# Start-up reordering of the cross-attention prologue: first weight and bias loads, PE warm-up length, and the order of the bias products against the first transposes and projections

A Trainium2 kernel in raw Bass, reviewed for correctness before it was run.

## The reference

~~~python
import numpy as np
import jax
import jax.numpy as jnp
def _softmax(x, axis=-1):
    return jax.nn.softmax(x, axis=axis)
def _gelu(x):
    return jax.nn.gelu(x, approximate=True)
def _silu(x):
    return jax.nn.silu(x)
def _sigmoid(x):
    return jax.nn.sigmoid(x)
def _layernorm(x, axis=-1, eps=1e-05):
    m = jnp.mean(x, axis=axis, keepdims=True)
    v = jnp.var(x, axis=axis, keepdims=True)
    return (x - m) / jnp.sqrt(v + eps)
def _scatter_add(tgt, idx, src, axis=0):
    return tgt.at[idx].add(src)
def _segment_sum(src, seg, n):
    return jax.ops.segment_sum(src, seg, n)
kernel_name = 'mk_perceiver_d1_seqx_r4_c2b384'
def setup_inputs(seed: int=0):
    np.random.seed(seed)
    _w = jnp.asarray
    def _rec_inputs():
        import jax
        import jax.numpy as jnp
        _rk = jax.random.key(seed)
        x = -0.0003929 + 0.9999 * jax.random.normal(jax.random.fold_in(_rk, 1), (32, 32, 256), jnp.float32)
        _lenS = 32 - jax.random.randint(jax.random.fold_in(_rk, 7), (32,), 0, max(1, 32 // 4) + 1, jnp.int32)
        _lenS2 = 257 - jax.random.randint(jax.random.fold_in(_rk, 8), (32,), 0, max(1, 257 // 4) + 1, jnp.int32)
        _ctx_1024P = jax.random.normal(jax.random.fold_in(_rk, 11), (32, 16, 256), jnp.float32)
        _ctx_1024c = jax.random.dirichlet(jax.random.fold_in(_rk, 511), 0.3 * jnp.ones((16,), jnp.float32), (32, 257))
        _ctx_1024t = jnp.einsum('bsk,bkd->bsd', _ctx_1024c, _ctx_1024P)
        _ctx_1024t = _ctx_1024t * jax.lax.rsqrt(jnp.mean(jnp.square(_ctx_1024t)) + 1e-12) * 0.953939
        ctx_1024 = 2.81802e-05 + 1.00001 * (_ctx_1024t + 0.3 * jax.random.normal(jax.random.fold_in(_rk, 611), (32, 257, 256), jnp.float32))
        return (x, ctx_1024)
    x, ctx_1024 = _rec_inputs()
    def _L0_xattn_setup():
        import jax, jax.numpy as jnp
        import numpy as np
        B, S, D = (8, 512, 256)
        def _xavier(key, shape):
            fan_in, fan_out = (shape[1], shape[0])
            limit = float(np.sqrt(6.0 / (fan_in + fan_out)))
            return jax.random.uniform(key, shape, jnp.float32, -limit, limit)
        key = jax.random.key(seed)
        ks = jax.random.split(key, 6)
        return {'Q': jax.random.normal(ks[0], (B, S, D), jnp.float32), 'K': jax.random.normal(ks[1], (B, S, D), jnp.float32), 'V': jax.random.normal(ks[2], (B, S, D), jnp.float32), 'Wq': _xavier(ks[3], (D, D)), 'bq': jnp.zeros((D,), jnp.float32), 'Wk': _xavier(ks[4], (D, D)), 'bk': jnp.zeros((D,), jnp.float32), 'Wv': _xavier(ks[5], (D, D)), 'bv': jnp.zeros((D,), jnp.float32)}
    _L0_xattn_all = _L0_xattn_setup()
    _L0_xattn_in = {k: v for k, v in _L0_xattn_all.items() if k in ('Wq', 'bq', 'Wk', 'bk', 'Wv', 'bv')}
    del _L0_xattn_all
    def _L0_attn_setup():
        import math
        import jax, jax.numpy as jnp
        import numpy as np
        B, T, D_MODEL = (4, 512, 256)
        H, HD = (16, 64)
        NF = 128
        EPS = 1e-06
        INV_SQRT_NF = 1.0 / math.sqrt(NF)
        def make_orf(key, head_dim, n_features, dtype=jnp.float32):
            n_blocks = math.ceil(n_features / head_dim)
            keys = jax.random.split(key, n_blocks)
            blocks = []
            for k in keys:
                g = jax.random.normal(k, (head_dim, head_dim), dtype)
                qm, _ = jnp.linalg.qr(g)
                blocks.append(qm)
            W = jnp.concatenate(blocks, axis=1)[:, :n_features]
            return W * jnp.asarray(math.sqrt(head_dim), dtype)
        def _favor_plus(x, W):
            sq = 0.5 * jnp.sum(x * x, axis=-1, keepdims=True)
            return jnp.exp(x @ W - sq) * INV_SQRT_NF
        def _causal_linear_attention(qp, kp, v):
            Bb, Hh = (qp.shape[0], qp.shape[1])
            def step(carry, qkv):
                S, z = carry
                q_t, k_t, v_t = qkv
                S = S + jnp.einsum('bhd,bhe->bhde', k_t, v_t)
                z = z + k_t
                num = jnp.einsum('bhd,bhde->bhe', q_t, S)
                den = jnp.einsum('bhd,bhd->bh', q_t, z) + EPS
                return ((S, z), num / den[..., None])
            S0 = jnp.zeros((Bb, Hh, NF, HD), qp.dtype)
            z0 = jnp.zeros((Bb, Hh, NF), qp.dtype)
            xs = (jnp.moveaxis(qp, 2, 0), jnp.moveaxis(kp, 2, 0), jnp.moveaxis(v, 2, 0))
            _, ys = jax.lax.scan(step, (S0, z0), xs)
            return jnp.moveaxis(ys, 0, 2)
        key = jax.random.key(seed)
        k0, k1, k2, k3, k4, k5 = jax.random.split(key, 6)
        s = 1.0 / math.sqrt(D_MODEL)
        x = jax.random.normal(k0, (B, T, D_MODEL), jnp.float32)
        Wq = jax.random.uniform(k1, (D_MODEL, H * HD), jnp.float32, -s, s)
        Wk = jax.random.uniform(k2, (D_MODEL, H * HD), jnp.float32, -s, s)
        Wv = jax.random.uniform(k3, (D_MODEL, H * HD), jnp.float32, -s, s)
        Wo = jax.random.uniform(k4, (H * HD, D_MODEL), jnp.float32, -s, s)
        W_feat = make_orf(k5, HD, NF)
        return {'x': x, 'Wq': Wq, 'Wk': Wk, 'Wv': Wv, 'Wo': Wo, 'W_feat': W_feat}
    _L0_attn_all = _L0_attn_setup()
    _L0_attn_in = {k: v for k, v in _L0_attn_all.items() if k in ('Wq', 'Wk', 'Wv', 'Wo', 'W_feat')}
    del _L0_attn_all
    def _L0_ffn_setup():
        import jax, jax.numpy as jnp
        import numpy as np
        EMBED_DIM = 256
        HIDDEN = 4 * EMBED_DIM
        BATCH, SEQ = (4, 1024)
        EPS = 1e-05
        def _quant_weight(w):
            s = jnp.clip(jnp.mean(jnp.abs(w)), EPS, None)
            wq = jnp.clip(jnp.round(w / s), -1.0, 1.0) * s
            return w + jax.lax.stop_gradient(wq - w)
        def _quant_act(x):
            scale = 127.0 / jnp.clip(jnp.max(jnp.abs(x), axis=-1, keepdims=True), EPS, None)
            xq = jnp.clip(jnp.round(x * scale), -128.0, 127.0) / scale
            return x + jax.lax.stop_gradient(xq - x)
        def _bitlinear(x, w):
            return jnp.einsum('bsi,oi->bso', _quant_act(x), _quant_weight(w))
        key = jax.random.key(seed)
        k1, k2, k3 = jax.random.split(key, 3)
        x = jax.random.normal(k1, (BATCH, SEQ, EMBED_DIM), dtype=jnp.float32)
        w1 = jax.random.normal(k2, (HIDDEN, EMBED_DIM), dtype=jnp.float32) * (1.0 / np.sqrt(EMBED_DIM))
        w2 = jax.random.normal(k3, (EMBED_DIM, HIDDEN), dtype=jnp.float32) * (1.0 / np.sqrt(HIDDEN))
        return {'x': x, 'w1': w1, 'w2': w2}
    _L0_ffn_all = _L0_ffn_setup()
    _L0_ffn_in = {k: v for k, v in _L0_ffn_all.items() if k in ('w1', 'w2')}
    del _L0_ffn_all
    return {'x': x, 'ctx_1024': ctx_1024, 'L0_xattn_Wq': _L0_xattn_in['Wq'], 'L0_xattn_bq': _L0_xattn_in['bq'], 'L0_xattn_Wk': _L0_xattn_in['Wk'], 'L0_xattn_bk': _L0_xattn_in['bk'], 'L0_xattn_Wv': _L0_xattn_in['Wv'], 'L0_xattn_bv': _L0_xattn_in['bv'], 'L0_attn_Wq': _L0_attn_in['Wq'], 'L0_attn_Wk': _L0_attn_in['Wk'], 'L0_attn_Wv': _L0_attn_in['Wv'], 'L0_attn_Wo': _L0_attn_in['Wo'], 'L0_attn_W_feat': _L0_attn_in['W_feat'], 'L0_ffn_w1': _L0_ffn_in['w1'], 'L0_ffn_w2': _L0_ffn_in['w2']}
def reference(x, ctx_1024, L0_xattn_Wq, L0_xattn_bq, L0_xattn_Wk, L0_xattn_bk, L0_xattn_Wv, L0_xattn_bv, L0_attn_Wq, L0_attn_Wk, L0_attn_Wv, L0_attn_Wo, L0_attn_W_feat, L0_ffn_w1, L0_ffn_w2):
    import jax
    import jax.numpy as jnp
    def _L0_xattn_ref(Q, K, V, Wq, bq, Wk, bk, Wv, bv):
        import jax, jax.numpy as jnp
        import numpy as np
        B, S, D = (8, 512, 256)
        def _xavier(key, shape):
            fan_in, fan_out = (shape[1], shape[0])
            limit = float(np.sqrt(6.0 / (fan_in + fan_out)))
            return jax.random.uniform(key, shape, jnp.float32, -limit, limit)
        q = jnp.einsum('bsd,ed->bse', Q, Wq) + bq
        k = jnp.einsum('bsd,ed->bse', K, Wk) + bk
        v = jnp.einsum('bsd,ed->bse', V, Wv) + bv
        attw = jnp.einsum('bqd,bkd->bqk', q, k)
        attw = jax.nn.softmax(attw, axis=-1)
        final = jnp.einsum('bqk,bkd->bqd', attw, v)
        return final
    def _L0_attn_ref(x, Wq, Wk, Wv, Wo, W_feat):
        import math
        import jax, jax.numpy as jnp
        import numpy as np
        B, T, D_MODEL = (4, 512, 256)
        H, HD = (16, 64)
        NF = 128
        EPS = 1e-06
        INV_SQRT_NF = 1.0 / math.sqrt(NF)
        def make_orf(key, head_dim, n_features, dtype=jnp.float32):
            n_blocks = math.ceil(n_features / head_dim)
            keys = jax.random.split(key, n_blocks)
            blocks = []
            for k in keys:
                g = jax.random.normal(k, (head_dim, head_dim), dtype)
                qm, _ = jnp.linalg.qr(g)
                blocks.append(qm)
            W = jnp.concatenate(blocks, axis=1)[:, :n_features]
            return W * jnp.asarray(math.sqrt(head_dim), dtype)
        def _favor_plus(x, W):
            sq = 0.5 * jnp.sum(x * x, axis=-1, keepdims=True)
            return jnp.exp(x @ W - sq) * INV_SQRT_NF
        def _causal_linear_attention(qp, kp, v):
            Bb, Hh = (qp.shape[0], qp.shape[1])
            def step(carry, qkv):
                S, z = carry
                q_t, k_t, v_t = qkv
                S = S + jnp.einsum('bhd,bhe->bhde', k_t, v_t)
                z = z + k_t
                num = jnp.einsum('bhd,bhde->bhe', q_t, S)
                den = jnp.einsum('bhd,bhd->bh', q_t, z) + EPS
                return ((S, z), num / den[..., None])
            S0 = jnp.zeros((Bb, Hh, NF, HD), qp.dtype)
            z0 = jnp.zeros((Bb, Hh, NF), qp.dtype)
            xs = (jnp.moveaxis(qp, 2, 0), jnp.moveaxis(kp, 2, 0), jnp.moveaxis(v, 2, 0))
            _, ys = jax.lax.scan(step, (S0, z0), xs)
            return jnp.moveaxis(ys, 0, 2)
        Bb, Tt, _ = x.shape
        def heads(W):
            return (x @ W).reshape(Bb, Tt, H, HD).transpose(0, 2, 1, 3)
        q, k, v = (heads(Wq), heads(Wk), heads(Wv))
        qp = _favor_plus(q, W_feat)
        kp = _favor_plus(k, W_feat)
        y = _causal_linear_attention(qp, kp, v)
        y = y.transpose(0, 2, 1, 3).reshape(Bb, Tt, H * HD)
        return y @ Wo
    def _L0_ffn_ref(x, w1, w2):
        import jax, jax.numpy as jnp
        import numpy as np
        EMBED_DIM = 256
        HIDDEN = 4 * EMBED_DIM
        BATCH, SEQ = (4, 1024)
        EPS = 1e-05
        def _quant_weight(w):
            s = jnp.clip(jnp.mean(jnp.abs(w)), EPS, None)
            wq = jnp.clip(jnp.round(w / s), -1.0, 1.0) * s
            return w + jax.lax.stop_gradient(wq - w)
        def _quant_act(x):
            scale = 127.0 / jnp.clip(jnp.max(jnp.abs(x), axis=-1, keepdims=True), EPS, None)
            xq = jnp.clip(jnp.round(x * scale), -128.0, 127.0) / scale
            return x + jax.lax.stop_gradient(xq - x)
        def _bitlinear(x, w):
            return jnp.einsum('bsi,oi->bso', _quant_act(x), _quant_weight(w))
        h = jax.nn.gelu(_bitlinear(x, w1), approximate=False)
        return _bitlinear(h, w2)
    x = x + _L0_xattn_ref(_layernorm(x, axis=-1), ctx_1024, ctx_1024, L0_xattn_Wq, L0_xattn_bq, L0_xattn_Wk, L0_xattn_bk, L0_xattn_Wv, L0_xattn_bv)
    x = x + _L0_attn_ref(_layernorm(x, axis=-1), L0_attn_Wq, L0_attn_Wk, L0_attn_Wv, L0_attn_Wo, L0_attn_W_feat)
    x = x + _L0_ffn_ref(_layernorm(x, axis=-1), L0_ffn_w1, L0_ffn_w2)
    return x
_drawn_inputs = setup_inputs
def setup_inputs(seed=0):
    import zlib
    import numpy as np
    out = dict(_drawn_inputs(seed))
    spreads = {'L0_xattn_bq': (0.0, 0.1), 'L0_xattn_bk': (0.0, 0.1), 'L0_xattn_bv': (0.0, 0.1)}
    factors = {}
    for name, (base, spread) in spreads.items():
        noise = np.random.default_rng([zlib.crc32(name.encode()), seed]).standard_normal(out[name].shape)
        drawn = base * np.exp(spread * noise) if base else spread * noise
        out[name] = jnp.asarray(drawn.astype(out[name].dtype))
    for name, factor in factors.items():
        out[name] = (out[name] * factor).astype(out[name].dtype)
    return out
~~~

## The kernel before

This version passed the check below.

Parts that the change does not touch are left out, as marked.

~~~python
from contextlib import ExitStack
import concourse.bass as bass
import numpy as np
from concourse import mybir
F32 = mybir.dt.float32
F32R = mybir.dt.float32r
BF16 = mybir.dt.bfloat16
ALU = mybir.AluOpType
ACT = mybir.ActivationFunctionType
AX = mybir.AxisListType
P = 128
B, T, D = 32, 32, 256
L = 257
NG = B * T // P
BG = P // T
PT = 2 * T
DC = D // P
H, HD, NF = 16, 64, 128
E = H * HD
HALF_E = E // 2
PAIRS = H // 2
STEPS = 2 * PAIRS
HALF = NG // 2
TOK = HALF * P
VW = HD + 1
HID = 4 * D
HC = HID // P
LN_EPS, DEN_EPS, Q_EPS = 1e-5, 1e-6, 1e-5
ROUND = 12582912.0
CB = 3
def build(nc, x, ctx, ctxT, xWq, bq, xWk, bk, xWvT, bv, aWq, aWk, aWv, aWo, Wf, w1T, w2T,
          ident_d, mask_d, seq_d, out):
    with ExitStack() as stack:
        def sem(name):
            return stack.enter_context(nc.semaphore(name))
        def bank(name, shape, dt=F32):
            return stack.enter_context(nc.psum_tensor(name, shape, dt))
# ... lines 38 to 52 left out
        w2q = keep.take("w2q", [P, HC, D], BF16)
        ident = keep.take("ident", [P, P])
        identb = keep.take("identb", [P, P], BF16)
        mask = keep.take("mask", [P, PT])
# ... lines 57 to 72 left out
        rden = keep.take("rden", [P, 2, 2 * HALF])
        bqk = keep.take("bqk", [P, 4, DC])
        v_aug = Region(keep.at)
        keep_v = v_aug
# ... lines 77 to 102 left out
        xwq = z.take("xwq", [P, DC, D])
        xwk = z.take("xwk", [P, DC, D])
        xwv = z.take("xwv", [P, DC, D])
        bvb = z.take("bvb", [P, D])
# ... lines 107 to 152 left out
        ld_cl = [sem(f"ld_cl{i}") for i in range(3)]
        ld_m, ld_bq, ld_bk, ld_ident, ld_bv = (sem(n) for n in ("ld_m", "ld_bq", "ld_bk", "ld_ident", "ld_bv"))
        ld_c, ld_wv, ld_xwv, ld_w1, ld_w2, ld_qk, ld_wo = (
            sem(n) for n in ("ld_consts", "ld_wv", "ld_xwv", "ld_w1", "ld_w2",
# ... lines 157 to 160 left out
        dve_step = sem("dve_step")
        setup_pool, setup_dve = sem("setup_pool"), sem("setup_dve")
        m_mm, m_h, m_l = sem("m_mm"), sem("m_h"), sem("m_l")
        u_mm, u_cp, v1_mm, v1_cp, id_cp = (sem(n) for n in ("u_mm", "u_cp", "v1_mm", "v1_cp", "id_cp"))
        res_b = sem("res_b")
        wv_h, wv_l = sem("wv_h"), sem("wv_l")
        split1, w_sum, w_bc, w_scale, w_half, w_low, w_quant = (
            sem(n) for n in ("split1", "w_sum", "w_bc", "w_scale", "w_half", "w_low", "w_quant"))
        ln_var = [sem(f"ln_var{i}") for i in range(3)]
        ln_rstd = [sem(f"ln_rstd{i}") for i in range(3)]
        ln_out = [sem(f"ln_out{i}") for i in range(3)]
        t_sum = sem("t_sum")
        xT_mm, xT_h, xT_l = sem("xT_mm"), sem("xT_h"), sem("xT_l")
        qk_mm, qk_cp = sem("qk_mm"), sem("qk_cp")
        sc_mm, sc_bias, sc_exp = sem("sc_mm"), sem("sc_bias"), sem("sc_exp")
        pT_mm, pT_cp = sem("pT_mm"), sem("pT_cp")
        av_mm, av_cp, avT_mm, avT_h, avT_l = (sem(n) for n in ("av_mm", "av_cp", "avT_mm", "avT_h", "avT_l"))
        wv_mm, x1_cp = sem("wv_mm"), sem("x1_cp")
        nT_mm, nT_h, nT_l = sem("nT_mm"), sem("nT_h"), sem("nT_l")
        v_mm, v_cp = sem("v_mm"), sem("v_cp")
        w_split, wo_split = sem("w_split"), sem("wo_split")
        a_mm = sem("a_mm")
        x_h, x_l = sem("x_h"), sem("x_l")
        sq_f, sq_h, sq_l = sem("sq_f"), sem("sq_h"), sem("sq_l")
        f_mm, f_exp = sem("f_mm"), sem("f_exp")
        s_mm, s_mask = sem("s_mm"), sem("s_mask")
        n_mm, n_den, n_rden, n_y = (sem(n) for n in ("n_mm", "n_den", "n_rden", "n_y"))
        out_scale = [sem(f"out_scale{i}") for i in range(2)]
        yT_mm, yT_a, yT_d, o_mm, x2_cp = (sem(n) for n in ("yT_mm", "yT_a", "yT_d", "o_mm", "x2_cp"))
        a_scale, ar_r, aq_r, aqT_mm, aqT_cp = (sem(n) for n in ("a_scale", "ar_r", "aq_r", "aqT_mm", "aqT_cp"))
        h_mm, h_act, h_scale, hr_r, hq_r, hqT_mm, hqT_cp, f2_mm, fin_r = (
            sem(n) for n in ("h_mm", "h_act", "h_scale", "hr_r", "hq_r", "hqT_mm", "hqT_cp", "f2_mm", "fin_r"))
        block = stack.enter_context(nc.Block())
        @block.sync
        def _(sp):
            def load_ctx(g):
                if g >= CB:
                    sp.wait_ge(sc_mm, g - CB + 1)
                sp.dma_start(cT[g % CB][:], ctxT[:, BG * g:BG * (g + 1), :].rearrange(
                    "(c p) b k -> p c b k", p=P)).then_inc(ld_cT[g % CB], 16)
                if g >= CB:
                    sp.wait_ge(av_mm, g - CB + 1)
                sp.dma_start(cn[g % CB][:], ctx[BG * g:BG * (g + 1), 0:2 * P, :].rearrange(
                    "b (p c) d -> p b c d", c=2)).then_inc(ld_cn[g % CB], 16)
            def load_pair(p):
                for t, w in enumerate((aWq, aWk)):
                    sp.dma_start(wp_raw[:, t], w.rearrange("(c p) n -> p c n", p=P)[:, :, p * P:(p + 1) * P]
                                 ).then_inc(ld_qk, 16)
            def load_x(n, g0, g1):
                sp.dma_start(res[:, g0:g1, :], x.rearrange("(g p) d -> p g d", p=P)[:, g0:g1, :]).then_inc(ld_x[n], 16)
            load_x(0, 0, 2)
            sp.dma_start(xwk[:], xWk.rearrange("(c p) d -> p c d", p=P)).then_inc(ld_m, 16)
            load_x(1, 2, 4)
            load_ctx(0)
            sp.dma_start(cT[1][:], ctxT[:, BG:2 * BG, :].rearrange("(c p) b k -> p c b k", p=P)).then_inc(ld_cT[1], 16)
            load_x(2, 4, NG)
            sp.dma_start(cn[1][:], ctx[BG:2 * BG, 0:2 * P, :].rearrange("b (p c) d -> p b c d", c=2)
                         ).then_inc(ld_cn[1], 16)
            sp.dma_start(cT[2][:], ctxT[:, 2 * BG:3 * BG, :].rearrange("(c p) b k -> p c b k", p=P)
                         ).then_inc(ld_cT[2], 16)
            sp.dma_start(cn[2][:], ctx[2 * BG:3 * BG, 0:2 * P, :].rearrange("b (p c) d -> p b c d", c=2)
                         ).then_inc(ld_cn[2], 16)
            sp.dma_start(wv_raw[:], aWv.rearrange("(c p) n -> p c n", p=P)).then_inc(ld_wv, 16)
            for g in range(3, NG):
                if g == NG - 2:
                    load_pair(0)
                    sp.dma_start(mask[:], mask_d).then_inc(ld_c, 16)
                    sp.dma_start(feat[0:HD, :], Wf).then_inc(ld_c, 16)
                    sp.dma_start(feat[HD:P, :], Wf).then_inc(ld_c, 16)
                load_ctx(g)
                if g in (3, 4):
                    for b in range(BG):
                        load_last(sp, b, 2 * g - 4, 4 * g - 8)
            sp.wait_ge(av_cp, NG)
            sp.dma_start(w1_raw[:], w1T.rearrange("(c p) n -> p c n", p=P)).then_inc(ld_w1, 16)
            sp.dma_start(w2_raw[:], w2T.rearrange("(c p) n -> p c n", p=P)).then_inc(ld_w2, 16)
            sp.dma_start(wo[:], aWo.rearrange("(c p) n -> p c n", p=P)).then_inc(ld_wo, 16)
            for p in range(1, PAIRS):
                sp.wait_ge(w_split, p * 2)
                load_pair(p)
            outv = out.rearrange("(g p) d -> g p d", p=P)
            for g in range(NG):
                sp.wait_ge(fin_r, g + 1)
                sp.dma_start(outv[g], fin[g % 2][:]).then_inc(stored[g % 2], 16)
            for s in stored:
                sp.wait_ge(s, 16 * NG // 2)
        @block.gpsimd
        def _(pool):
            nc.gpsimd.memset(ones[:], 1.0).then_inc(setup_pool, 1)
            nc.gpsimd.memset(va[:, :, :, HD:VW], 1.0).then_inc(setup_pool, 1)
            def x_rstd(j):
                pool.wait_ge(ln_var[0], j + 1)
                nc.gpsimd.tensor_tensor(lnr[:, 0, 2 * j:2 * j + 2], lnv[:, 0, 2 * j:2 * j + 2],
                                        mh[:, 0:2], ALU.pow).then_inc(ln_rstd[0], 1)
            def add_bias(g):
                pool.wait_ge(ln_out[0], g + 1)
                if g == 0:
                    pool.wait_ge(ld_bv, 16)
                nc.gpsimd.tensor_tensor(res[:, g, :], res[:, g, :], bvb[:], ALU.add).then_inc(res_b, 1)
            def rstd(n, g):
                pool.wait_ge(ln_var[n], g + 1)
                nc.gpsimd.tensor_tensor(lnr[:, n, g:g + 1], lnv[:, n, g:g + 1], mh[:, 0:1],
# ... lines 263 to 351 left out
        def _(act):
# ... lines 353 to 360 left out
            def qk(j):
                at = (j % 2) * 2 * P
                for m in range(DC):
                    act.wait_ge(qk_mm, 2 * j + m + 1 if j < 2 else 2 * j + 2)
                    if j == 0 and m == 0:
                        act.wait_ge(u_cp, 1)
                    nc.scalar.activation(qkT[j // 2][:, m, at:at + 2 * P], qk_bank(j, m), ACT.Identity,
                                         bias=bqk[:, 2, m:m + 1]).then_inc(qk_cp, 1)
            def exp(g):
                act.wait_ge(sc_bias, g + 1)
                if g >= 2:
                    act.wait_ge(pT_mm, g - 1)
                    act.wait_ge(av_cp, g - 1)
                nc.scalar.activation(prob[g % 2][:, 0:L], b1[:, 0:L], ACT.Exp, bias=sm[:, 2, g:g + 1],
                                     accum_out=sm[:, 3, g:g + 1]).then_inc(sc_exp, 1)
            def pTc(g):
                act.wait_ge(pT_mm, g + 1)
                if g >= 1:
                    act.wait_ge(av_mm, g)
                copy(pT[:], b3[:, 0:2 * P]).then_inc(pT_cp, 1)
            def avT(g):
                act.wait_ge(avT_mm, g + 1)
                if g >= 1:
                    act.wait_ge(wv_mm, g)
                copy(avT_hi[:], b4[:, D:2 * D]).then_inc(avT_h, 1)
            def nT(g):
                act.wait_ge(nT_mm, g + 1)
                copy(nT_hi[:, :, g * P:(g + 1) * P], b3[:, D:2 * D]).then_inc(nT_h, 1)
            def vcopy(g, hh):
                act.wait_ge(v_mm, 2 * g + hh + 1)
                if g == 0:
                    act.wait_ge(setup_pool, 2)
                copy(va[:, g, hh * 8:hh * 8 + 8, 0:HD], (b2[:], b6)[hh].rearrange("p (h d) -> p h d", d=HD)
                     ).then_inc(v_cp, 1)
            def weight_sum(n, raw, junk_out, load):
                act.wait_ge(load, 16)
                nc.scalar.activation(junk_out, raw, ACT.Abs, accum_out=wsum[:, n:n + 1]).then_inc(w_sum, 1)
            def squares(s, *ts):
                for t in ts or (0, 1):
                    act.wait_ge(a_mm, s * 2 + 1 + t)
                    if s >= 2:
                        act.wait_ge(sq_l, 2 * (s - 2) + t + 1)
                        act.wait_ge(f_mm, 4 * (s - 2) + 2 * t + 2)
                    nc.scalar.activation(sq[s % 2][t][:], proj_bank(s, t), ACT.Square).then_inc(sq_f, 1)
                    nc.scalar.activation(sq_hi[s % 2][t][:], proj_bank(s, t), ACT.Square).then_inc(sq_h, 1)
            def split_wv(hh):
                if hh == 0:
                    act.wait_ge(ld_wv, 16)
                cols = slice(HALF_E * hh, HALF_E * (hh + 1))
                copy(wv_hi[:, :, cols], wv_raw[:, :, cols]).then_inc(wv_h, 1)
            act.dma_start(xwq[:], xWq.rearrange("(c p) d -> p c d", p=P)).then_inc(ld_m, 16)
            act.dma_start(bqk[:, 0, :], bq).then_inc(ld_bq, 16)
            act.dma_start(ident[:], ident_d).then_inc(ld_ident, 16)
            act.dma_start(bqk[:, 1, :], bk).then_inc(ld_bk, 16)
            act.dma_start(xwv[:], xWvT.rearrange("(c p) d -> p c d", p=P)).then_inc(ld_xwv, 16)
            for b in range(BG):
                load_last(act, b, 0, 2)
            act.dma_start(bvb[:], bv.rearrange("(a d) -> a d", a=1).broadcast_to([P, D])).then_inc(ld_bv, 16)
            act.wait_ge(m_mm, 1)
            copy(m_hi[:], b4.rearrange("p (c d) -> p c d", c=DC)).then_inc(m_h, 1)
            xT(0)
            qk(0)
            xT(1)
            for i in range(NG + 3):
                if i == NG + 1:
                    squares(0, 0)
                if 0 <= i - 1 < NG:
                    avT(i - 1)
                if 0 <= i - 2 < NG:
                    nT(i - 2)
                if i < NG:
                    exp(i)
                if i == 0:
                    qk(1)
                if 0 <= i - 3 < NG:
                    vcopy(i - 3, 0)
                if i < NG:
                    pTc(i)
                if i == 2:
                    split_wv(0)
                    split_wv(1)
                if i == 2 or i == 4:
                    xT((i + 2) // 2)
                if i == 3 or i == 5:
                    qk((i + 1) // 2)
                if i == NG + 1:
                    squares(0, 1)
                if 0 <= i - 3 < NG:
                    vcopy(i - 3, 1)
            def features(s):
                if s >= 2:
                    act.wait_ge(s_mm, s - 1)
                for t in range(2):
                    for a in range(2):
                        act.wait_ge(f_mm, 4 * s + 2 * t + a + 1)
                        nc.scalar.activation(phi[s % 2][t][a][:], (b2, b3)[a][:], ACT.Exp).then_inc(f_exp, 1)
            for i in range(1, STEPS + 1):
                if i < STEPS:
                    squares(i)
                features(i - 1)
                if i == 1:
                    weight_sum(0, w1_raw[:], w1q[:], ld_w1)
                if i == 2:
                    weight_sum(1, w2_raw[:], w2q[:], ld_w2)
# ... lines 465 to 513 left out
        def _(dve):
# ... lines 515 to 522 left out
            def settle():
                dve.wait_ge(dve_step, count[0])
            def stats(n, g0, g1):
                for g in range(g0, g1):
                    mark(nc.vector.bn_stats(lns[:, n, g, :], res[:, g, :]))
                settle()
                for g in range(g0, g1):
                    mark(nc.vector.bn_aggr(lnm[:, n, g, :], lns[:, n, g, :]))
                settle()
                nc.vector.tensor_scalar(lnv[:, n, g0:g1], lnm[:, n, g0:g1, 1], LN_EPS, None,
                                        ALU.add).then_inc(ln_var[n], 1)
            def normalise(dst, n, g):
                dve.wait_ge(ln_rstd[n], g // 2 + 1 if n == 0 else g + 1)
                return nc.vector.tensor_scalar(dst, res[:, g, :], lnm[:, n, g, 0:1], lnr[:, n, g:g + 1],
                                               ALU.subtract, ALU.mult)
            def x_norm(g):
                if g >= HALF:
                    dve.wait_ge(xT_mm, (g - HALF) // 2 + 1)
                    dve.wait_ge(t_sum, g - HALF + 1)
                normalise(xn[:, g % HALF, :], 0, g).then_inc(ln_out[0], 1)
            def xT(j):
                dve.wait_ge(xT_h, j + 1)
                if j >= 2:
                    dve.wait_ge(qk_mm, 2 * j - 2)
                at = slice((j % 2) * 2 * P, (j % 2 + 1) * 2 * P)
                nc.vector.tensor_tensor(xT_lo[:, :, at], b5.rearrange("p (c n) -> p c n", c=DC),
                                        xT_hi[:, :, at].bitcast(F32), ALU.subtract).then_inc(xT_l, 1)
            def t_dot(g):
                dve.wait_ge(ln_out[0], g + 1)
                dve.wait_ge(xT_mm, g // 2 + 1)
                nc.vector.tensor_tensor_reduce(xn[:, g % HALF, :], xn[:, g % HALF, :], v1b[:, 0:D], 1.0, 0.0, ALU.mult,
                                               ALU.add, sm[:, 6, g:g + 1]).then_inc(t_sum, 1)
            def t_bias(j):
                t_dot(2 * j)
                t_dot(2 * j + 1)
                dve.wait_ge(t_sum, 2 * j + 2)
                link(nc.vector.tensor_scalar(sm[:, 5, 2 * j:2 * j + 2], sm[:, 6, 2 * j:2 * j + 2],
                                             v1b[:, D:D + 1], None, ALU.add))
            nc.vector.memset(mh[:], -0.5).then_inc(setup_dve, 1)
            nc.vector.memset(neg_half[:].bitcast(F32), -0.5).then_inc(setup_dve, 1)
            dve.wait_ge(ld_x[0], 16)
            stats(0, 0, 2)
            x_norm(0)
            x_norm(1)
            dve.wait_ge(ld_x[1], 16)
            stats(0, 2, 4)
            dve.wait_ge(m_h, 1)
            nc.vector.tensor_tensor(m_lo[:], b4.rearrange("p (c d) -> p c d", c=DC), m_hi[:].bitcast(F32),
                                    ALU.subtract).then_inc(m_l, 1)
            xT(0)
            x_norm(2)
            x_norm(3)
            dve.wait_ge(u_mm, 1)
            nc.vector.tensor_copy(bqk[:, 2, :], b2[:, 0:2 * DC].rearrange("p (c t) -> p c t", c=DC)[:, :, 0]
                                  ).then_inc(u_cp, 1)
            dve.wait_ge(v1_mm, 1)
            nc.vector.tensor_copy(v1b[:], b3[:, 0:D + 2]).then_inc(v1_cp, 1)
            dve.wait_ge(v1_cp, 1)
            t_bias(0)
            xT(1)
            def avT(g):
                dve.wait_ge(avT_h, g + 1)
                if g >= 1:
                    dve.wait_ge(wv_mm, g)
                nc.vector.tensor_tensor(avT_lo[:], b4[:, D:2 * D], avT_hi[:].bitcast(F32),
                                        ALU.subtract).then_inc(avT_l, 1)
            def softmax_bias(g):
                dve.wait_ge(sc_mm, g + 1)
                link(nc.vector.tensor_reduce(sm[:, 0, g:g + 1], b1[:, 0:L], AX.X, ALU.max))
                link(nc.vector.tensor_tensor(sm[:, 1, g:g + 1], sm[:, 0, g:g + 1], sm[:, 5, g:g + 1], ALU.add))
                nc.vector.tensor_tensor(sm[:, 2, g:g + 1], sm[:, 5, g:g + 1], sm[:, 1, g:g + 1],
                                        ALU.subtract).then_inc(sc_bias, 1)
            def avc(g):
                dve.wait_ge(av_mm, g + 1)
                if g >= 1:
                    dve.wait_ge(avT_mm, g)
                if g in (0, 2, 4):
                    dve.wait_ge(ld_cl[g // 2], 16 * BG)
                nc.vector.scalar_tensor_tensor(out=av[:], in0=cl[:, g, :], scalar=prob[g % 2][:, L - 1:L],
                                               in1=b4[:, 0:D], op0=ALU.mult, op1=ALU.add).then_inc(av_cp, 1)
            def x1(g):
                dve.wait_ge(wv_mm, g + 1)
                dve.wait_ge(res_b, g + 1)
                nc.vector.scalar_tensor_tensor(out=res[:, g, :], in0=b0[:, 0:D], scalar=sm[:, 4, g:g + 1],
                                               in1=res[:, g, :], op0=ALU.mult, op1=ALU.add).then_inc(x1_cp, 1)
            def x2_norm(g):
                if g >= 2:
                    dve.wait_ge(nT_mm, g - 1)
                normalise(xn2[g % 2][:], 1, g).then_inc(ln_out[1], 1)
            def nT(g):
                dve.wait_ge(nT_h, g + 1)
                nc.vector.tensor_tensor(nT_lo[:, :, g * P:(g + 1) * P], b3[:, D:2 * D].rearrange("p (c n) -> p c n", c=DC),
                                        nT_hi[:, :, g * P:(g + 1) * P].bitcast(F32), ALU.subtract).then_inc(nT_l, 1)
            def inverse_sum(g):
                dve.wait_ge(sc_exp, g + 1)
                mark(nc.vector.reciprocal(sm[:, 4, g:g + 1], sm[:, 3, g:g + 1]))
            def weight_scales():
                dve.wait_ge(w_bc, 1)
                nc.vector.tensor_scalar(wsum[:, 2:4], b5[:, 508:510], 1.0 / (D * HID), Q_EPS, ALU.mult,
                                        ALU.max).then_inc(w_scale, 1)
                dve.wait_ge(w_scale, 1)
                for at, half in ((4, 0.5), (6, -0.5)):
                    nc.vector.tensor_scalar(wsum[:, at:at + 2], wsum[:, 2:4], half, None, ALU.mult).then_inc(w_half, 1)
            def copies(s, *ts):
                for t in ts or (0, 1):
                    dve.wait_ge(sq_h, 2 * s + t + 1)
# ... lines 629 to 642 left out
            for i in range(NG + 3):
# ... lines 644 to 675 left out
                if i == 1:
                    x_norm(4)
                    x_norm(5)
                if i == 2:
                    split_wv_low(0, 0)
                    split_wv_low(0, 1)
                if i == 3:
                    x_norm(6)
                    x_norm(7)
                if i == 6:
                    nc.vector.tensor_copy(identb[:], ident[:]).then_inc(id_cp, 1)
                    dve.wait_ge(ld_c, 48)
                    split_features()
# ... lines 689 to 735 left out
                dve.wait_ge(o_mm, g + 1)
                nc.vector.tensor_tensor(res[:, g, :], b2[:, 0:D], res[:, g, :], ALU.add).then_inc(x2_cp, 1)
                dve.wait_ge(x2_cp, g + 1)
                stats(2, g, g + 1)
            def scales(k, n, g, ready):
                link(nc.vector.tensor_scalar(qsc[:, k + 1, g:g + 1], qsc[:, k, g:g + 1], Q_EPS, 1.0 / 127.0,
                                             ALU.max, ALU.mult))
                nc.vector.reciprocal(qsc[:, k + 2, g:g + 1], qsc[:, k + 1, g:g + 1]).then_inc(ready, 1)
                nc.vector.tensor_scalar(qsc[:, k + 3, g:g + 1], qsc[:, k + 1, g:g + 1], wsum[:, 2 + n:3 + n],
                                        None, ALU.mult).then_inc(out_scale[n], 1)
            def quant_a(g):
                if g >= 1:
                    dve.wait_ge(ar_r, g)
                normalise(xn3[:], 2, g).then_inc(ln_out[2], 1)
                dve.wait_ge(ln_out[2], g + 1)
                link(nc.vector.tensor_reduce(qsc[:, 0, g:g + 1], xn3[:], AX.X, ALU.max, apply_absolute_value=True))
                scales(0, 0, g, a_scale)
            def quant_h(g):
                dve.wait_ge(h_act, 2 * g + 2)
                link(nc.vector.tensor_reduce(qsc[:, 4, g:g + 1], hid[g % 2][:], AX.X, ALU.max,
                                             apply_absolute_value=True))
                scales(4, 1, g, h_scale)
            def final(g):
                dve.wait_ge(f2_mm, g + 1)
                dve.wait_ge(out_scale[1], g + 1)
                if g >= 2:
                    dve.wait_ge(stored[g % 2], 16 * (g // 2))
                nc.vector.scalar_tensor_tensor(out=fin[g % 2][:], in0=b7[:, 0:D], scalar=qsc[:, 7, g:g + 1],
                                               in1=res[:, g, :], op0=ALU.mult, op1=ALU.add).then_inc(fin_r, 1)
            for i in range(NG + 4):
                if 0 <= i - 4 < NG:
                    final(i - 4)
                if 0 <= i - 2 < NG:
                    quant_h(i - 2)
                if i < NG:
                    x2(i)
                if i + 1 < NG:
                    yTc(i + 1)
                if i < NG:
                    quant_a(i)
        @block.tensor
        def _(pe):
            def three(acc, l_hi, l_lo, r_hi, r_lo, first, last):
                pe.matmul(acc, l_hi, r_lo, start=first, stop=False)
                pe.matmul(acc, l_lo, r_hi, start=False, stop=False)
                return pe.matmul(acc, l_hi, r_hi, start=False, stop=last)
            def warm(n):
                for _ in range(n):
                    pe.matmul(b1[:, 0:P], ones[:], ones[:], start=True, stop=True)
            pe.wait_ge(setup_pool, 1)
            warm(20)
            pe.wait_ge(ld_m, 32)
            for m in range(DC):
                for c in range(DC):
                    mm = pe.matmul(b4[:, m * D:(m + 1) * D], xwq[:, c, m * P:(m + 1) * P], xwk[:, c, :],
                                   start=(c == 0), stop=(c == DC - 1))
            mm.then_inc(m_mm, 1)
            def bias_u():
                pe.wait_ge(ld_bq, 16)
                for m in range(DC):
                    for c in range(DC):
                        mm = pe.matmul(b2[:, 2 * m:2 * m + 2], xwk[:, c, m * P:(m + 1) * P],
                                       bqk[:, 0, c:c + 1].broadcast_to([P, 2]), start=(c == 0), stop=(c == DC - 1))
                mm.then_inc(u_mm, 1)
            def bias_v1():
                pe.wait_ge(ld_bk, 16)
                for c in range(DC):
                    pe.matmul(b3[:, 0:D], bqk[:, 1, c:c + 1].broadcast_to([P, P]), xwq[:, c, :],
                              start=(c == 0), stop=(c == DC - 1))
                for c in range(DC):
                    mm = pe.matmul(b3[:, D:D + 2], bqk[:, 1, c:c + 1].broadcast_to([P, P]),
                                   bqk[:, 0, c:c + 1].broadcast_to([P, 2]), start=(c == 0), stop=(c == DC - 1))
                mm.then_inc(v1_mm, 1)
            def xT(j):
                pe.wait_ge(ln_out[0], 2 * j + 2)
                if j == 0:
                    pe.wait_ge(ld_ident, 16)
                if j >= 1:
                    pe.wait_ge(xT_l, j)
                for k in range(2):
                    for c in range(DC):
                        mm = pe.transpose(b5[:, c * D + k * P:c * D + (k + 1) * P],
                                          xn[:, (2 * j + k) % HALF, c * P:(c + 1) * P], ident[:])
                mm.then_inc(xT_mm, 1)
            def qk(j):
                pe.wait_ge(xT_l, j + 1)
                if j == 0:
                    pe.wait_ge(m_l, 1)
                if j >= 1:
                    pe.wait_ge(qk_cp, 2 * j)
                at = slice((j % 2) * 2 * P, (j % 2 + 1) * 2 * P)
                for m in range(DC):
                    for c in range(DC):
                        mm = three(qk_bank(j, m), m_hi[:, c, m * P:(m + 1) * P], m_lo[:, c, m * P:(m + 1) * P],
                                   xT_hi[:, c, at], xT_lo[:, c, at], c == 0, c == DC - 1)
                    mm.then_inc(qk_mm, 1)
            def scores(g):
                if g % 2 == 0:
                    pe.wait_ge(qk_cp, g + 2)
                pe.wait_ge(ld_cT[g % CB], 16 * (g // CB + 1))
                if g >= 1:
# ... lines 837 to 843 left out
            def pTt(g):
# ... lines 845 to 849 left out
                for c in range(2):
                    mm = pe.transpose(b3[:, c * P:(c + 1) * P], prob[g % 2][:, c:2 * P:2], ident[:])
                mm.then_inc(pT_mm, 1)
            def avm(g):
# ... lines 854 to 856 left out
                    pe.wait_ge(av_cp, g)
                for c in range(2):
                    for b in range(BG):
                        mm = pe.matmul(b4[T * b:T * (b + 1), 0:D], pT[:, c, T * b:T * (b + 1)],
                                       cn[g % CB][:, b, c, :], start=(c == 0), stop=(c == 1))
                mm.then_inc(av_mm, 1)
            def avTt(g):
                pe.wait_ge(av_cp, g + 1)
                if g >= 1:
                    pe.wait_ge(avT_l, g)
                for c in range(DC):
                    mm = pe.transpose(b4[:, D + c * P:D + (c + 1) * P], av[:, c * P:(c + 1) * P], ident[:])
                mm.then_inc(avT_mm, 1)
            def wv(g):
                pe.wait_ge(avT_l, g + 1)
                if g == 0:
                    pe.wait_ge(split1, 3)
                if g >= 1:
                    pe.wait_ge(x1_cp, g)
                for c in range(DC):
                    mm = three(b0[:, 0:D], avT_hi[:, c, :], avT_lo[:, c, :], xwv_hi[:, c, :], xwv_lo[:, c, :],
                               c == 0, c == DC - 1)
                mm.then_inc(wv_mm, 1)
            def nT(g):
                pe.wait_ge(ln_out[1], g + 1)
                pe.wait_ge(pT_cp, min(g + 2, NG))
                if g >= 1:
                    pe.wait_ge(nT_l, g)
                for c in range(DC):
                    mm = pe.transpose(b3[:, D + c * P:D + (c + 1) * P], xn2[g % 2][:, c * P:(c + 1) * P], ident[:])
                mm.then_inc(nT_mm, 1)
            def values(g, hh):
                pe.wait_ge(nT_l, g + 1)
                if g == 0:
                    pe.wait_ge(wv_l, 2 * hh + 2)
                    pe.wait_ge((u_cp, qk_cp)[hh], (1, 4)[hh])
                if g >= 1:
                    pe.wait_ge(v_cp, 2 * g + hh - 1)
                for c in range(DC):
                    mm = three((b2[:], b6)[hh], nT_hi[:, c, g * P:(g + 1) * P], nT_lo[:, c, g * P:(g + 1) * P],
                               wv_hi[:, c, 512 * hh:512 * (hh + 1)], wv_lo[:, c, 512 * hh:512 * (hh + 1)],
                               c == 0, c == DC - 1)
                mm.then_inc(v_mm, 1)
            def project(s, h, ts=(0, 1)):
                for t in ts:
                    for c in range(DC):
                        mm = three(proj_bank(s, t), wp_hi[:, t, c, :], wp_lo[:, t, c, :],
                                   nT_hi[:, c, TOK * h:TOK * (h + 1)], nT_lo[:, c, TOK * h:TOK * (h + 1)],
                                   c == 0, c == DC - 1)
                    mm.then_inc(a_mm, 1)
            xT(0)
            bias_u()
            warm(4)
            qk(0)
            bias_v1()
            xT(1)
            for i in range(NG + 3):
                if i < NG:
                    scores(i)
                if i == 0:
                    qk(1)
                if i == NG + 1:
                    pe.wait_ge(w_split, 2)
                    pe.wait_ge(xT_l, 4)
                    project(0, 0, (0,))
                if 0 <= i - 1 < NG:
                    avTt(i - 1)
                if 0 <= i - 2 < NG:
                    nT(i - 2)
                if 0 <= i - 3 < NG:
                    values(i - 3, 0)
                if 0 <= i - 1 < NG:
                    wv(i - 1)
                if i == 2 or i == 4:
                    xT((i + 2) // 2)
                if i == 3 or i == 5:
                    qk((i + 1) // 2)
                if i < NG:
                    pTt(i)
                if i == NG + 1:
                    pe.wait_ge(qk_cp, 8)
                    project(0, 0, (1,))
                if 0 <= i - 3 < NG:
                    values(i - 3, 1)
                if i < NG:
                    avm(i)
            def exponents(s, t):
                h = s % 2
                pe.wait_ge(x_l, 2 * s + t + 1)
                pe.wait_ge(sq_l, 2 * s + t + 1)
                terms = ((feat_hi, x_hi[h][t]), (feat_lo, x_hi[h][t]), (feat_hi, x_lo[h][t]),
                         (neg_half, sq_hi[h][t]), (neg_half, sq_lo[h][t]))
                for n, (w, v) in enumerate(terms):
                    for a in range(2):
                        if n == 0 and 4 * s + 2 * t + a >= 2:
                            pe.wait_ge(f_exp, 4 * s + 2 * t + a - 1)
                        rows = slice(HD * a, HD * (a + 1))
                        mm = pe.matmul((b2, b3)[a][:], w[rows, :], v[rows, :], start=(n == 0), stop=(n == 4))
                        if n == 4:
                            mm.then_inc(f_mm, 1)
            def attention(s):
                h = s % 2
                pe.wait_ge(f_exp, 4 * s + 4)
                if s >= 2:
                    pe.wait_ge(s_mask, s - 1)
# ... lines 962 to 999 left out
            def yTt(g):
                pe.wait_ge(n_y, 4 * PAIRS - 2 if g < HALF else 4 * PAIRS)
                for c in range(2):
                    if g >= 1:
                        pe.wait_ge(yT_d, 2 * g - 1 + c)
                    for k in range(4):
                        mm = pe.transpose((b0, b1)[c][:, k * P:(k + 1) * P], y[:, g, (4 * c + k) * P:(4 * c + k + 1) * P],
                                          ident[:])
                    mm.then_inc(yT_mm, 1)
            exponents(STEPS - 1, 0)
# ... lines 1010 to 1075 left out
def kernel(**inputs):
# ... lines 1077 to 1083 left out
    data = {
        "x": a["x"].reshape(B * T, D), "ctx": ctx, "ctxT": ctx.transpose(2, 0, 1),
        "xWq": a["L0_xattn_Wq"], "bq": a["L0_xattn_bq"].reshape(DC, P).T, "xWk": a["L0_xattn_Wk"], "bk": a["L0_xattn_bk"].reshape(DC, P).T,
        "xWvT": a["L0_xattn_Wv"].T, "bv": a["L0_xattn_bv"],
        "aWq": a["L0_attn_Wq"], "aWk": a["L0_attn_Wk"], "aWv": a["L0_attn_Wv"], "aWo": a["L0_attn_Wo"],
        "Wf": a["L0_attn_W_feat"], "w1T": a["L0_ffn_w1"].T, "w2T": a["L0_ffn_w2"].T,
        "ident_d": np.eye(P, dtype=np.float32),
        "mask_d": causal.astype(np.float32) / NF,
        "seq_d": (rows[:, None] // T == np.arange(BG)[None, :]).astype(np.float32),
# ... lines 1093 to 1095 left out
    for name, v in data.items():
        v = np.ascontiguousarray(v)
        arrays[f"in_{name}"] = v
        args[name] = nc.dram_tensor(f"in_{name}", v.shape, F32, kind="ExternalInput").ap()
    args["out"] = nc.dram_tensor("out", (B * T, D), F32, kind="ExternalOutput").ap()
# ... lines 1101 to 1104 left out
~~~

## The change

The change shortens the head of the kernel, before the first scores can be formed. The `xWk` load moves ahead of `x` so that the product M = Wq^T Wk can begin sooner, and the warm-up is cut to ten matmuls with the four-matmul filler dropped. The `bias_v1` products now fill the time in which the PE would wait for the first normalised groups, and `bk` is loaded earlier to suit. On the Vector engine the copy of `u` moves ahead of `x_norm(2)` and `x_norm(3)`, so that ScalarE can evacuate the first projection earlier.

~~~diff
--- before.py
+++ after.py
@@ -207,10 +207,10 @@
                     sp.dma_start(wp_raw[:, t], w.rearrange("(c p) n -> p c n", p=P)[:, :, p * P:(p + 1) * P]
                                  ).then_inc(ld_qk, 16)
             def load_x(n, g0, g1):
                 sp.dma_start(res[:, g0:g1, :], x.rearrange("(g p) d -> p g d", p=P)[:, g0:g1, :]).then_inc(ld_x[n], 16)
+            sp.dma_start(xwk[:], xWk.rearrange("(c p) d -> p c d", p=P)).then_inc(ld_m, 16)
             load_x(0, 0, 2)
-            sp.dma_start(xwk[:], xWk.rearrange("(c p) d -> p c d", p=P)).then_inc(ld_m, 16)
             load_x(1, 2, 4)
             load_ctx(0)
             sp.dma_start(cT[1][:], ctxT[:, BG:2 * BG, :].rearrange("(c p) b k -> p c b k", p=P)).then_inc(ld_cT[1], 16)
             load_x(2, 4, NG)
@@ -408,11 +408,11 @@
                     act.wait_ge(ld_wv, 16)
                 cols = slice(HALF_E * hh, HALF_E * (hh + 1))
                 copy(wv_hi[:, :, cols], wv_raw[:, :, cols]).then_inc(wv_h, 1)
             act.dma_start(xwq[:], xWq.rearrange("(c p) d -> p c d", p=P)).then_inc(ld_m, 16)
+            act.dma_start(bqk[:, 1, :], bk).then_inc(ld_bk, 16)
+            act.dma_start(ident[:], ident_d).then_inc(ld_ident, 16)
             act.dma_start(bqk[:, 0, :], bq).then_inc(ld_bq, 16)
-            act.dma_start(ident[:], ident_d).then_inc(ld_ident, 16)
-            act.dma_start(bqk[:, 1, :], bk).then_inc(ld_bk, 16)
             act.dma_start(xwv[:], xWvT.rearrange("(c p) d -> p c d", p=P)).then_inc(ld_xwv, 16)
             for b in range(BG):
                 load_last(act, b, 0, 2)
             act.dma_start(bvb[:], bv.rearrange("(a d) -> a d", a=1).broadcast_to([P, D])).then_inc(ld_bv, 16)
@@ -569,13 +569,13 @@
             dve.wait_ge(m_h, 1)
             nc.vector.tensor_tensor(m_lo[:], b4.rearrange("p (c d) -> p c d", c=DC), m_hi[:].bitcast(F32),
                                     ALU.subtract).then_inc(m_l, 1)
             xT(0)
-            x_norm(2)
-            x_norm(3)
             dve.wait_ge(u_mm, 1)
             nc.vector.tensor_copy(bqk[:, 2, :], b2[:, 0:2 * DC].rearrange("p (c t) -> p c t", c=DC)[:, :, 0]
                                   ).then_inc(u_cp, 1)
+            x_norm(2)
+            x_norm(3)
             dve.wait_ge(v1_mm, 1)
             nc.vector.tensor_copy(v1b[:], b3[:, 0:D + 2]).then_inc(v1_cp, 1)
             dve.wait_ge(v1_cp, 1)
             t_bias(0)
@@ -782,9 +782,9 @@
             def warm(n):
                 for _ in range(n):
                     pe.matmul(b1[:, 0:P], ones[:], ones[:], start=True, stop=True)
             pe.wait_ge(setup_pool, 1)
-            warm(20)
+            warm(10)
             pe.wait_ge(ld_m, 32)
             for m in range(DC):
                 for c in range(DC):
                     mm = pe.matmul(b4[:, m * D:(m + 1) * D], xwq[:, c, m * P:(m + 1) * P], xwk[:, c, :],
@@ -903,13 +903,12 @@
                         mm = three(proj_bank(s, t), wp_hi[:, t, c, :], wp_lo[:, t, c, :],
                                    nT_hi[:, c, TOK * h:TOK * (h + 1)], nT_lo[:, c, TOK * h:TOK * (h + 1)],
                                    c == 0, c == DC - 1)
                     mm.then_inc(a_mm, 1)
+            bias_v1()
             xT(0)
             bias_u()
-            warm(4)
             qk(0)
-            bias_v1()
             xT(1)
             for i in range(NG + 3):
                 if i < NG:
                     scores(i)
~~~

## The check

The check is the build for the chip, then a run in the instruction-level simulator with its race detector on. The run must end, and the outputs must be finite and agree with the reference within bounds. The ways it can end:

A. it passes
B. a data race: two accesses to the same memory (SBUF, PSUM or DRAM) that nothing orders, a PSUM bank conflict among them
C. a semaphore race: a wait that different increments can meet, or an increment or clear that is not ordered with a wait and can change what the wait sees
D. deadlock or hang: instructions wait on each other for ever, whether the build finds the cycle, the simulator stops, or the run times out
E. NaN or inf turns up in an output or on the way
F. wrong values: finite, but they differ from the reference by more than the check allows
G. a read of memory that was never written or still holds another tile's data, or an access out of bounds
H. the build refuses the kernel: no space, an operand or instruction that the hardware rules do not allow, or a check of the builder such as low-precision accumulation
I. the chip stops the program with an error

## The review, before the run

**Least trusted place: `bias_v1()` in its new position.** It opens with `pe.wait_ge(ld_bk, 16)` and nothing else. Its first loop reads `bqk[:, 1, c:c + 1]` and `xwq`, covered by `ld_bk` and by the earlier `pe.wait_ge(ld_m, 32)`. Its second loop forms bk·bq, and its moving operand is `bqk[:, 0, c:c + 1].broadcast_to([P, 2])`, which is the `bq` slice.

That slice is written by `act.dma_start(bqk[:, 0, :], bq).then_inc(ld_bq, 16)`. The only PE wait on `ld_bq` shown is in `bias_u()`.

- Old PE order: M, `xT(0)`, `bias_u()`, `warm(4)`, `qk(0)`, `bias_v1()`. The `ld_bq` wait preceded `bias_v1` in program order and covered it silently.
- New PE order: M, `bias_v1()`, `xT(0)`, `bias_u()`. Before the read, the PE has waited only on `setup_pool` ≥ 1, `ld_m` ≥ 32 and `ld_bk` ≥ 16. None of these implies that `bq` has landed.

The DMA reorder makes it worse. ACT now issues `xwq`, `bk`, `ident`, `bq`, so `bq` is issued after `bk` and after a 64 KiB load. The Trainium skill's DMA page says DMAs on one queue are not ordered in completion, and that only the full count shows a transfer's data landed. The DMA write of `bqk[:, 0, :]` and the PE read of it are therefore unordered.

Timing may hide the bad value. The M product and the first `bias_v1` loop run before the read, so `bq` may well have arrived. If it has not, the read is of memory that was never written, on the path through `v1b[:, D:D + 1]` into `sm[:, 5]`. A race detector that follows semaphores should object either way.

**Other points checked**

- `ld_m`: two increments of 16, on SP and ACT, against one wait for 32. Moving `xwk` ahead of `load_x(0, ...)` keeps this sound.
- `ld_ident`, `ld_bk` and `ld_bq` are separate semaphores with one DMA each, so the reorder makes no count ambiguous.
- Bank `b3`: `bias_v1` is now its first PE writer. DVE reads it after `v1_mm` and signals `v1_cp`. The later `b3` writer `pTt` still follows in PE order; its wait lies in omitted, unchanged lines.
- The two `b3` groups run one after the other in disjoint columns. The second `start` clears bits of a finished group only.
- Bank `b2`: `bias_u` writes it and DVE waits `u_mm` ≥ 1. The next writer shown, `values(0, 0)`, waits `u_cp` ≥ 1.
- Bank `b1`: fewer warm-up matmuls change nothing. They are on the same engine as the later scores, and their result is unused.
- Bank `b4`: M is read by ACT (`m_h`) and DVE (`m_l`). `qk(0)` waits `m_l` ≥ 1 as before.
- DVE order: `xT(0)`, then `u_mm`, then `x_norm(2)` and `x_norm(3)`. `bias_u` needs only `xwk` and `ld_bq`, and it stands after PE `xT(0)`, which needs `ln_out[0]` ≥ 2 from `x_norm(0)` and `x_norm(1)`. No cycle.
- PE `xT(1)` needs `ln_out[0]` ≥ 4, reached after `u_cp`. `u_mm` is already behind it in PE order. No cycle.
- ACT `qk(0)` needs `u_cp` ≥ 1, which now comes earlier. Safe.
- `t_bias(0)` still follows `v1_cp` and `xT_mm` ≥ 1.
- Shapes, dtypes, allocation and arithmetic are unchanged.

A `pe.wait_ge(ld_bq, 16)` at the head of `bias_v1` would close the hole.

Chances: A 5%, B 85%, C 2%, D 1%, E 3%, F 1%, G 3%, H 0%, I 0%.

Forecast: B

## The result

The version failed with a data race.

~~~text
RaceCondition: Single-core race (core 0)
READ(bqk_75) without proper synchronization with prior op WRITE(bqk_75) that updates ld_bq to 16, but this READ only waited on ld_bq >= 0. The prior op is SDMA packets on HWDGE queue of Activation (qActDynamicHW) engines 0,1,2,3,4,5,6,7,8,9,10,11,12,13,14,15 (#3 on engine 0).
Prior Instruction I-590 : ACT DMACopy out=[dt.float32@bqk_75_set:[[8, 128], [1, 2]]] in=[dt.float32@in_bq_set:[[2, 128], [1, 2]]] queue=qActDynamicHW mode=Copy oob_is_err=True cce_op=AluOpType.bypass single_packet=False ant_dge_precooked=True  update:S[ld_bq]+=16
Current Instruction I-2191 :  PE Matmult out=[dt.float32@b3_set+256:[[512, 128], [1, 2]]] in=[dt.float32@bqk_75_set:[[8, 128], [0, 2]], dt.float32@bqk_75_set+2:[[8, 128], [0, 128]]] start_tensor_calc=True stop_tensor_calc=False tile_size=(128, 128) tile_position=(0, 0) 
~~~

## The repair

A later version passed the same check. Against the failing version:

~~~diff
--- before.py
+++ after.py
@@ -793,18 +793,19 @@
             def bias_u():
                 pe.wait_ge(ld_bq, 16)
                 for m in range(DC):
                     for c in range(DC):
                         mm = pe.matmul(b2[:, 2 * m:2 * m + 2], xwk[:, c, m * P:(m + 1) * P],
                                        bqk[:, 0, c:c + 1].broadcast_to([P, 2]), start=(c == 0), stop=(c == DC - 1))
                 mm.then_inc(u_mm, 1)
             def bias_v1():
                 pe.wait_ge(ld_bk, 16)
+                pe.wait_ge(ld_bq, 16)
                 for c in range(DC):
                     pe.matmul(b3[:, 0:D], bqk[:, 1, c:c + 1].broadcast_to([P, P]), xwq[:, c, :],
                               start=(c == 0), stop=(c == DC - 1))
                 for c in range(DC):
                     mm = pe.matmul(b3[:, D:D + 2], bqk[:, 1, c:c + 1].broadcast_to([P, P]),
                                    bqk[:, 0, c:c + 1].broadcast_to([P, 2]), start=(c == 0), stop=(c == DC - 1))
                 mm.then_inc(v1_mm, 1)
             def xT(j):
                 pe.wait_ge(ln_out[0], 2 * j + 2)
~~~

## Why

The fault is a wait that the old order of PE code supplied and the new order does not. The second loop of `bias_v1()` uses `bqk[:, 0, c:c + 1].broadcast_to([P, 2])` as its moving operand. That is the `bq` slice, written by `act.dma_start(bqk[:, 0, :], bq).then_inc(ld_bq, 16)`. The function itself waits only with `pe.wait_ge(ld_bk, 16)`.

Before the change, the PE ran `xT(0)`, `bias_u()`, `warm(4)`, `qk(0)`, `bias_v1()`. `bias_u()` begins with `pe.wait_ge(ld_bq, 16)`. Since that stood earlier in the same PE program, the read in `bias_v1()` was covered.

After the change, `bias_v1()` is called straight after the M product, ahead of `xT(0)` and `bias_u()`. By then the PE has waited for `setup_pool` at 1, `ld_m` at 32 and `ld_bk` at 16. None of these counts the `bq` transfer. This is what the tool reports as "this READ only waited on ld_bq >= 0".

The message identifies the matmul.

- The output `b3_set+256` with two columns is `b3[:, D:D + 2]`, as D is 256.
- The moving operand starts at offset 0 of `bqk`, with step 0 and count 2. That is `bqk[:, 0, 0:1]` broadcast to two columns.
- The stationary operand is at offset 2, which is `bqk[:, 1, 0:1]`, as DC is 2.
- `start_tensor_calc=True` and `stop_tensor_calc=False` make it the trip c = 0 of the second loop.
- The earlier operation is the ACT DMA from `in_bq`, which carries `S[ld_bq]+=16`.

The first loop of `bias_v1()` is not at fault. It reads `bqk[:, 1, c:c + 1]`, covered by `ld_bk`, and `xwq`, covered by `ld_m`.

The change also moved the `bq` DMA behind `bk` and `ident` on the ACT queue. This can make it arrive later. `bk` and `bq` have separate semaphores, and in the new order `bk` is issued first, so the wait for it says nothing of `bq`.

The repair is one added line, `pe.wait_ge(ld_bq, 16)`, after the wait on `ld_bk` at the head of `bias_v1()`. It holds the PE until the whole transfer has been counted, and every later PE read of `bq` follows it. This cures the ordering and does more than quiet the detector. The same wait in `bias_u()` is now met at once and does no harm. The repair leaves the DMA reorder, the warm-up cut, the moved DVE copy of `u` and the new call order as they were, and that version passed, so none of these is a fault under this check.

Placing the wait between the two loops would order the read equally well and could let the first loop start sooner (not run). The message does not show whether `bq` had in fact landed when the matmul ran. It reports a missing order, not a wrong value.

## On a chip

The race is real on a chip: by the Trainium skill's page "DMA: Bandwidth & Descriptors", only the full count shows that a transfer's data has landed, and here none of the PE's waits before the read implies that for `bq`, so the matmul could read stale SBUF bytes. In the lines shown, the affected value reaches `sm[:, 5]`, which `softmax_bias` adds and then subtracts, so a modest finite wrong value would cancel apart from rounding, while a NaN, an infinity or a very large value could spoil the softmax. No chip run is shown, so how often the data would be late is open.

## The review in hindsight

The review was right in both cause and letter. The step that decided it was to list every operand of the moved `bias_v1()` with the semaphore that covers it, and to find that `bqk[:, 0, c:c + 1]` had none: "the PE has waited only on `setup_pool` ≥ 1, `ld_m` ≥ 32 and `ld_bk` ≥ 16". It also showed that the old order had borrowed the wait in `bias_u()`, and the line it proposed is the one the repair adds.

One gap is in the account of harm. The review followed the value into `sm[:, 5]` and stopped there. `softmax_bias` forms `sm[:, 1]` as the maximum plus `sm[:, 5]` and then subtracts it from `sm[:, 5]`. In the lines shown, a moderate stale value would therefore nearly cancel, and a comparison of outputs could miss this race.

## What to carry to other kernels

When a block of instructions moves earlier within one engine's program, list every operand it reads and find the wait that covers each one in the new order. A wait inside a neighbouring function may have been covering the block only because that function ran first. When two slices of one tile are loaded by two DMAs, wait for both completions, on two semaphores as here or by one wait for the full count of both as with `ld_m`, since the completion of the transfer issued first tells nothing about the later one, even on the same queue. It is safer for each block to state all its own waits, because repeating a `wait_ge` that the same engine has already passed does no harm to correctness as long as the semaphore only rises, as `ld_bq` does here.
